# A change to a kernel

A Trainium2 kernel in Tile for eight cores. Each change is traced through the code before it is run; then its result is given, and at the end why.

## The inputs

From the reference program:

~~~python
kernel_name = 'mk_flamingo_gated_d1_seqx_r4_a3a7af'
~~~

The reference program's inputs, by name, type and shape, before any split over the cores:

~~~text
x: bfloat16 [16, 256, 256]
ctx_1024: bfloat16 [16, 256, 256]
g_xattn: bfloat16 [1]
g_ffn: bfloat16 [1]
L0_xattn_wq: bfloat16 [256, 256]
L0_xattn_wk: bfloat16 [256, 256]
L0_xattn_wv: bfloat16 [256, 256]
L0_ffn_Wg: bfloat16 [8, 256]
L0_ffn_W1: bfloat16 [8, 704, 256]
L0_ffn_W2: bfloat16 [8, 704, 256]
L0_ffn_W3: bfloat16 [8, 256, 704]
~~~

## The kernel

This version passes the check below.

~~~python
import concourse.bass as bass
from concourse import mybir
from concourse.dve_ops import TENSOR_MUL_SAT, TENSOR_SCALAR_MUL_SAT
from concourse.libnrt import ArmIdentity, fabric_of
F32 = mybir.dt.float32
BF = mybir.dt.bfloat16
FH = mybir.dt.float16
I32 = mybir.dt.int32
U32 = mybir.dt.uint32
AF = mybir.ActivationFunctionType
ALU = mybir.AluOpType
AX = mybir.AxisListType
ET = mybir.EngineType
GROUPS = [list(range(8))]
BIG = 3.0e38
def input_shard_spec():
    ax = ("core_a", "core_b", "hbm")
    return {
        "x": (ax, None, None),
        "ctx_1024": (ax, None, None),
        "L0_ffn_W1": (ax, None, None),
        "L0_ffn_W2": (ax, None, None),
        "L0_ffn_W3": (ax, None, None),
    }
def chip_arms():
    arms = {}
    for k in range(128):
        a = ArmIdentity(k, n=128)
        arms[a.logical] = a
    return arms
def kernel(tc, ins, outs):
    nc = tc.nc
    x_d, c_d = ins["x"], ins["ctx_1024"]
    w1_d, w2_d, w3_d = ins["L0_ffn_W1"], ins["L0_ffn_W2"], ins["L0_ffn_W3"]
    out_d = outs[0]
    V, A, G, T, SP = nc.vector, nc.scalar, nc.gpsimd, nc.tensor, nc.sync
    arms, fab = chip_arms(), fabric_of(None)
    def root_of(arm):
        t = arms[arm.logical - arm.logical % 8].pa
        return t, fab.reachable_engines(arm.pa.rid, arm.pa.se_id, t.rid, t.se_id)
    with tc.sbuf_pool(name="sb", bufs=1) as sb, tc.psum_pool(name="ps", bufs=1) as pp:
        def tl(name, shape, dt, **kw):
            return sb.tile(shape, dt, name=name, **kw)
        bank = [pp.tile([128, 512], F32, name=f"bank{i}") for i in range(8)]
        def bv(i, dt=F32):
            return bank[i][:] if dt == F32 else bank[i][:].bitcast(dt)
        cyc = [0, 1, 2, 3, 4, 5]
        def nxt():
            i = cyc.pop(0)
            cyc.append(i)
            return i
        with tc.manual_schedule(engines={ET.PE, ET.Activation, ET.DVE, ET.Pool}):
            wc = tl("wc", [128, 11, 256], BF, tag="r3")
            w3 = tl("w3", [128, 2, 704], BF, tag="r0")
            gx = tl("gx", [128, 2], BF)
            wg = tl("wg", [8, 256], BF)
            def warm(n, i=None):
                for _ in range(n):
                    T.matmul(bv(7)[:, 64:512] if i is None else bv(i), lhsT=zz[:, 0:128], rhs=zz[:, 0:448 if i is None else 512], start=True, stop=True)
            wqk = tl("wqk", [128, 3, 2, 256], BF, tag="r2")
            xb = tl("xb", [128, 2, 2, 256], BF)
            cb = tl("cb", [128, 2, 2, 256], BF)
            SP.dma_start(out=wc[:, 1:6, :], in_=w1_d[0, 0:640, :].rearrange("(p j) d -> p j d", j=5))
            A.dma_start(out=wg[:], in_=ins["L0_ffn_Wg"][:, :])
            for i, nm in ((0, "L0_xattn_wq"), (1, "L0_xattn_wk")):
                (SP, A)[i].dma_start(out=wqk[:, i, :, :], in_=ins[nm][:, :].rearrange("(t p) h -> p t h", p=128))
            SP.dma_start(out=cb[:].rearrange("p b j d -> p b (j d)"), in_=c_d[:, :, :].rearrange("b (p j) d -> p b (j d)", j=2))
            A.dma_start(out=xb[:].rearrange("p b j d -> p b (j d)"), in_=x_d[:, :, :].rearrange("b (p j) d -> p b (j d)", j=2))
            SP.dma_start(out=wc[:, 6:11, :], in_=w2_d[0, 0:640, :].rearrange("(p j) d -> p j d", j=5))
            A.dma_start(out=wqk[:, 2, :, :], in_=ins["L0_xattn_wv"][:, :].rearrange("(t p) h -> p t h", p=128))
            SP.dma_start(out=w3[:], in_=w3_d[0, :, :].rearrange("(t p) h -> p t h", p=128))
            cs, xs = [cb[:, b] for b in range(2)], [xb[:, b] for b in range(2)]
            idb = tl("idb", [128, 128], BF)
            idh = tl("idh", [128, 128], FH)
            ones = tl("ones", [128, 128], BF)
            tri = tl("tri", [128, 128], BF)
            io256 = tl("io256", [128, 256], BF)
            io512 = tl("io512", [128, 512], FH)
            io8 = tl("io8", [128, 8], F32)
            iof = tl("iof", [128, 512], F32, tag="q1")
            zz = tl("zz", [128, 512], BF)
            mh = tl("mh", [128, 4], F32)
            z8 = tl("z8", [128, 8], F32)
            ci = tl("ci", [128, 4], I32)
            wT = tl("wT", [128, 22, 128], BF)
            w3T = tl("w3T", [128, 6, 2, 128], BF)
            WT1 = tl("WT1", [128, 8, 1536], BF)
            WT2 = tl("WT2", [128, 8, 1280], BF)
            W3 = tl("W3", [128, 8, 1536], BF)
            ev = tl("ev", [128, 8, 2, 2, 256], BF)
            V.memset(zz[:], 0.0)
            V.memset(mh[:], -0.5)
            V.memset(z8[:], 0.0)
            for i, v in enumerate((1, 2, 256, 768)):
                V.memset(ci[:, i:i + 1], v)
            dum = tl("dum", [128, 2], F32)
            A.activation(out=dum[:], in_=mh[:, 0:2], func=AF.Tanh)
            G.memset(ones[:], 1.0)
            G.affine_select(out=idb[:], in_=ones[:], compare_op=ALU.is_equal, fill=0.0, base=0,
                            pattern=[[1, 128]], channel_multiplier=-1)
            G.dma_start(out=wc[0:64, 0, :], in_=w1_d[0, 640:704, :])
            G.dma_start(out=wc[64:128, 0, :], in_=w2_d[0, 640:704, :])
            G.memset(w3T[64:128, 5, :, :], 0.0)
            G.dma_start(out=gx[:, 0:1], in_=ins["g_xattn"][:].unsqueeze(0).broadcast_to([128, 1]))
            G.dma_start(out=gx[:, 1:2], in_=ins["g_ffn"][:].unsqueeze(0).broadcast_to([128, 1]))
            G.tensor_copy(out=idh[:], in_=idb[:])
            G.affine_select(out=tri[:], in_=ones[:], compare_op=ALU.is_ge, fill=0.0, base=0,
                            pattern=[[1, 128]], channel_multiplier=-1)
            for i in range(6):
                T.matmul(bv(i), lhsT=zz[:, 0:128], rhs=zz[:], start=True, stop=True)
            why = "a group has 256 tokens and 512 pairs"
            _, cr = nc.values_load_multi_w_load_instructions(
                ci[0:1, 0:4], engines=(ET.Activation, ET.DVE, ET.PE), min_val=1, max_val=768, skip_runtime_bounds_check_because=why)
            c1, c2, c256, c768 = cr
            gs = tl("gs", [8, 1], F32)
            wgc = tl("wgc", [8, 256], BF)
            wgf = tl("wgf", [8, 256], F32)
            wgh = tl("wgh", [8, 2, 256], BF)
            wgT = tl("wgT", [128, 2, 2, 8], BF)
            A.activation(out=wgc[:], in_=wg[:], func=AF.Identity, scale=-1.0 / 256, accum_out=gs[:])
            A.activation(out=wgh[:, 0, :], in_=wg[:], func=AF.Identity, bias=gs[:])
            th = tl("th", [128, 2], F32)
            G.tensor_scalar(out=wgf[:], in0=wg[:], scalar1=gs[:], scalar2=None, op0=ALU.add)
            G.tensor_tensor(out=wgh[:, 1, :], in0=wgf[:], in1=wgh[:, 0, :], op=ALU.subtract)
            A.activation(out=th[:], in_=gx[:], func=AF.Tanh)
            wcoll = tc.collective(replica_groups=GROUPS, shared_outs=[WT1[:], WT2[:], W3[:]], sems=3, stream="w")
            wcc = wcoll.__enter__()
            def w_tr(blocks, p):
                for i, (t, j) in enumerate(blocks):
                    T.transpose(p[:, i * 128:(i + 1) * 128], wc[:, j, t * 128:(t + 1) * 128], idb[:])
            def w_out(eng, o0, n, p):
                eng(out=wT[:, o0:o0 + n, :].rearrange("p j q -> p (j q)"), in_=p[:, 0:n * 128])
            for t in range(2):
                w_tr([(t, j) for j in range(1, 6)], bv(t, BF))
                w_out(V.tensor_copy, 2 + t * 5, 5, bv(t, BF))
            wqkT = tl("wqkT", [128, 3, 2, 256], BF, tag="r1")
            cx = [tl(f"cx{b}", [128, 2, 2, 2, 128], BF) for b in range(2)]
            def tr_qkv(i, p):
                for ht in range(2):
                    for dt in range(2):
                        T.transpose(p[:, ht * 256 + dt * 128: ht * 256 + dt * 128 + 128],
                                    wqk[:, i, dt, ht * 128:(ht + 1) * 128], idb[:])
            def tr_cx(b, p):
                for w, src in enumerate((cs[b], xs[b])):
                    for dt in range(2):
                        for j in range(2):
                            o = ((w * 2 + dt) * 2 + j) * 128
                            T.transpose(p[:, o:o + 128], src[:, j, dt * 128:(dt + 1) * 128], idb[:])
            def cx_out(b, w, p):
                A.copy(out=cx[b][:, w, :, :, :].rearrange("p t j q -> p (t j q)"), in_=p[:, w * 512:w * 512 + 512])
            for i in (1, 0):
                tr_qkv(i, bv(2, BF)[:, i * 512:(i + 1) * 512])
            V.tensor_copy(out=wqkT[:, 0:2, :, :].rearrange("p i a b -> p (i a b)"), in_=bv(2, BF))
            w_tr([(0, 0), (1, 0)], bv(5, BF))
            w_out(A.copy, 0, 2, bv(5, BF))
            winc1 = wcc.remote_dma_broadcast_einops(
                WT1[:], wT[:, 0:12, :].rearrange("p j q -> p (j q)"), remote_sem=wcc.sems[0], repeat="R p f -> S p R f")
            G.memset(ev[:].rearrange("p a b c d -> p (a b c d)").bitcast(F32), 0.0)
            warm(1, 6)
            tr_cx(0, bv(3, BF))
            cx_out(0, 0, bv(3, BF))
            cx_out(0, 1, bv(3, BF))
            warm(1, 7)
            pm = [bv(m)[:, 0:256] for m in (1, 2)]
            for m in range(2):
                for k in range(2):
                    T.matmul(pm[m], lhsT=wqkT[:, 1, k, m * 128:(m + 1) * 128], rhs=wqkT[:, 0, k, :], start=k == 0, stop=k == 1)
            for hl in range(2):
                for dt in range(2):
                    T.transpose(bv(6, BF)[:, (hl * 2 + dt) * 8:(hl * 2 + dt) * 8 + 8], wgh[:, hl, dt * 128:(dt + 1) * 128], idb[0:8, 0:8])
            V.tensor_copy(out=wgT[:].rearrange("p a b c -> p (a b c)"), in_=bv(6, BF)[:, 0:32])
            w_tr([(0, j) for j in range(6, 11)], bv(0, BF))
            w_tr([(1, j) for j in range(6, 11)], bv(7, BF))
            tr_cx(1, bv(4, BF))
            tr_qkv(2, bv(5, BF)[:, 0:512])
            st = tl("st", [128, 4, 6], F32)
            mv = tl("mv", [128, 4, 2], F32)
            rs = tl("rs", [128, 4], F32)
            ms = tl("ms", [128, 2], F32)
            Mh = tl("Mh", [128, 2, 2, 256], BF, tag="q0")
            def x_stat(*qs):
                for q in qs:
                    V.bn_stats(out=st[:, q, :], in_=xs[q // 2][:, q % 2, :])
            def x_agg(b):
                for q in (b * 2, b * 2 + 1):
                    V.bn_aggr(out=mv[:, q, :], in_=st[:, q, :])
            def x_rs(b):
                r = rs[:, b * 2:b * 2 + 2]
                V.tensor_scalar(out=r, in0=mv[:, b * 2:b * 2 + 2, 1], scalar1=1e-5, scalar2=None, op0=ALU.add)
                G.tensor_tensor(out=r, in0=r, in1=mh[:, 0:2], op=ALU.pow)
            for m in range(2):
                V.tensor_reduce(out=ms[:, m:m + 1], in_=pm[m], axis=AX.X, op=ALU.add)
            V.tensor_scalar(out=ms[:], in0=ms[:], scalar1=-1.0 / 256, scalar2=None, op0=ALU.mult)
            for m in range(2):
                A.activation(out=Mh[:, 0, m, :], in_=pm[m], func=AF.Identity, bias=ms[:, m:m + 1])
            w_out(V.tensor_copy, 12, 5, bv(0, BF))
            for m in range(2):
                V.scalar_tensor_tensor(out=Mh[:, 1, m, :], in0=pm[m], scalar=ms[:, m:m + 1],
                                       in1=Mh[:, 0, m, :], op0=ALU.add, op1=ALU.subtract)
            cx_out(1, 0, bv(4, BF))
            A.copy(out=wqkT[:, 2, :, :].rearrange("p a b -> p (a b)"), in_=bv(5, BF)[:, 0:512])
            w_out(A.copy, 17, 5, bv(7, BF))
            winc2 = wcc.remote_dma_broadcast_einops(
                WT2[:], wT[:, 12:22, :].rearrange("p j q -> p (j q)"), remote_sem=wcc.sems[1], repeat="R p f -> S p R f")
            x_stat(0, 1)
            x_agg(0)
            x_rs(0)
            GW = [tl(f"GW{b}", [128, 2, 2, 256], BF) for b in range(2)]
            vv = [tl(f"vv{b}", [128, 2, 256], FH) for b in range(2)]
            pGv = []
            for b in range(2):
                pG = bv((0, 5)[b])
                for m in range(2):
                    n = 0
                    for hl in range(2):
                        for k in range(2):
                            T.matmul(pG[:, m * 256:(m + 1) * 256], lhsT=Mh[:, hl, k, m * 128:(m + 1) * 128],
                                     rhs=cx[b][:, 0, k, :, :].rearrange("p j q -> p (j q)"), start=n == 0, stop=n == 3)
                            n += 1
                pGv.append(pG.rearrange("p (m d) -> p m d", m=2))
                A.copy(out=GW[b][:, 0, :, :], in_=pGv[b])
                if b == 0:
                    cx_out(1, 1, bv(4, BF))
            def gw_lo(b):
                V.tensor_tensor(out=GW[b][:, 1, :, :], in0=pGv[b], in1=GW[b][:, 0, :, :], op=ALU.subtract)
            gw_lo(0)
            Pt = [tl(f"P{b}", [128, 2, 256], FH) for b in range(2)]
            nb = [tl(f"nb{b}", [128, 2], F32) for b in range(2)]
            sm = [tl(f"sm{b}", [128, 2], F32) for b in range(2)]
            wu = tl("wu", [128, 2, 16], BF)
            vw = [tl(f"vw{b}", [128, 2, 2, 8], FH) for b in range(2)]
            def logits(b):
                pl = [bv(i)[:, 0:256] for i in ((1, 2), (5, 0))[b]]
                for hl in range(2):
                    for j in range(2):
                        for k in range(2):
                            T.matmul(pl[j], lhsT=cx[b][:, 1, k, j, :], rhs=GW[b][:, hl, k, :], start=hl + k == 0, stop=hl + k == 2)
                return pl
            def s_red(b, pl, j):
                V.tensor_reduce(out=nb[b][:, j:j + 1], in_=pl[j], axis=AX.X, op=ALU.max)
            def s_exp(b, pl, j):
                V.scalar_tensor_tensor(out=nb[b][:, j:j + 1], in0=nb[b][:, j:j + 1], scalar=-1.0,
                                       in1=rs[:, b * 2 + j:b * 2 + j + 1], op0=ALU.mult, op1=ALU.mult)
                A.activation(out=Pt[b][:, j, :], in_=pl[j], func=AF.Exp, bias=nb[b][:, j:j + 1],
                             scale=rs[:, b * 2 + j:b * 2 + j + 1], accum_out=sm[b][:, j:j + 1])
            def vw_evac(b):
                ps = bv(6 + b)
                V.tensor_copy(out=vw[b][:, 0, :, :].rearrange("p j e -> p (j e)"), in_=ps[:, 0:16])
                V.tensor_tensor(out=vw[b][:, 1, :, :].rearrange("p j e -> p (j e)"), in0=ps[:, 0:16],
                                in1=vw[b][:, 0, :, :].rearrange("p j e -> p (j e)"), op=ALU.subtract)
            pu = bv(6)[:, 128:144]
            for m in range(2):
                n = 0
                for k in range(2):
                    for hl in range(2):
                        T.matmul(pu[:, m * 8:m * 8 + 8], lhsT=wqkT[:, 2, k, m * 128:(m + 1) * 128], rhs=wgT[:, hl, k, :],
                                 start=n == 0, stop=n == 3)
                        n += 1
            V.tensor_copy(out=wu[:, 0, :], in_=pu)
            V.tensor_tensor(out=wu[:, 1, :], in0=pu, in1=wu[:, 0, :], op=ALU.subtract)
            x_stat(2, 3)
            pl0 = logits(0)
            s_red(0, pl0, 0)
            s_red(0, pl0, 1)
            s_exp(0, pl0, 0)
            s_exp(0, pl0, 1)
            gw_lo(1)
            x_agg(1)
            x_rs(1)
            G.iota(iof[:], pattern=[[1, 512]], base=1, channel_multiplier=0,
                   allow_small_or_imprecise_dtypes=True)
            G.tensor_scalar(out=io8[:], in0=iof[:, 0:8], scalar1=-1.0, scalar2=None, op0=ALU.add)
            G.tensor_copy(out=io256[:], in_=iof[:, 0:256])
            G.tensor_copy(out=io512[:], in_=iof[:])
            pv = [bv(3 + b) for b in range(2)]
            for b in range(2):
                for j in range(2):
                    for k in range(2):
                        T.matmul(pv[b][:, j * 256:(j + 1) * 256], lhsT=cx[b][:, 0, k, j, :], rhs=wqk[:, 2, k, :], start=k == 0, stop=k == 1)
            def vv_out(b):
                A.copy(out=vv[b][:].rearrange("p j d -> p (j d)"), in_=pv[b])
            vv_out(0)
            for b in range(2):
                ps = bv(6 + b)
                for j in range(2):
                    n = 0
                    for k in range(2):
                        for hl in range(2):
                            T.matmul(ps[:, j * 8:j * 8 + 8], lhsT=cx[b][:, 0, k, j, :], rhs=wu[:, hl, k * 8:k * 8 + 8], start=n == 0, stop=n == 3)
                            n += 1
            pl1 = logits(1)
            w3p, w3q = bv(4, BF), bv(1, BF)[:, 0:512]
            def w3_tr(js):
                for j in js:
                    for dt in range(2):
                        o = (j * 2 + dt) * 128
                        if j < 4:
                            T.transpose(w3p[:, o:o + 128], w3[:, dt, 0:640].rearrange("p (q j) -> p j q", j=5)[:, j, :], idb[:])
                        elif j == 4:
                            T.transpose(w3q[:, o - 1024:o - 896], w3[:, dt, 0:640].rearrange("p (q j) -> p j q", j=5)[:, j, :], idb[:])
                        else:
                            T.transpose(w3q[0:64, o - 1024:o - 896], w3[:, dt, 640:704], idb[:])
            def w3_out(a, n, eng):
                if a < 4:
                    eng(out=w3T[:, a:a + n, :, :].rearrange("p j t q -> p (j t q)"), in_=w3p[:, a * 256:(a + n) * 256])
                else:
                    eng(out=w3T[:, 4, :, :].rearrange("p t q -> p (t q)"), in_=w3q[:, 0:256])
                    eng(out=w3T[0:64, 5, :, :].rearrange("p t q -> p (t q)"), in_=w3q[0:64, 256:512])
            def w3_send():
                wi = wcc.remote_dma_broadcast_einops(
                    W3[:], w3T[:].rearrange("p j t q -> p (j t q)"), remote_sem=wcc.sems[2], repeat="R p f -> S p R f")
                wcc.wait_inc(wcc.sems[0], winc1, acquire=[WT1[:]])
                wcc.wait_inc(wcc.sems[1], winc2, acquire=[WT2[:]])
                wcc.wait_inc(wcc.sems[2], wi, acquire=[W3[:]])
                wcoll.__exit__(None, None, None)
            PT = [tl(f"PT{b}", [128, 2, 2, 128], FH) for b in range(2)]
            x1 = [tl(f"x1_{b}", [128, 2, 256], F32) for b in range(2)]
            xtb = [tl(f"xtb{b}", [128, 2, 256], BF) for b in range(2)]
            S = [tl(f"S{b}", [128, 2, 8, 256], BF) for b in range(2)]
            rank = [tl(f"rank{b}", [128, 24], F32) for b in range(2)]
            oh = [tl(f"oh{b}", [128, 2, 2, 8], BF) for b in range(2)]
            wts = [tl(f"wts{b}", [128, 2, 2], F32) for b in range(2)]
            po_ = [None, None]
            mx8 = [tl(f"mx8{b}", [128, 2, 8], F32) for b in range(2)]
            ix8 = [tl(f"ix8{b}", [128, 2, 8], U32) for b in range(2)]
            msk = [tl(f"msk{b}", [128, 2, 8], BF) for b in range(2)]
            posm = [tl(f"posm{b}", [128, 2, 8], F32) for b in range(2)]
            st2 = [tl(f"st2{b}", [128, 2, 6], F32) for b in range(2)]
            mv2 = [tl(f"mv2{b}", [128, 2, 2], F32) for b in range(2)]
            rs2 = [tl(f"rs2{b}", [128, 2], F32) for b in range(2)]
            nbm = [tl(f"nbm{b}", [128, 2], F32) for b in range(2)]
            nbi = [tl(f"nbi{b}", [128, 2, 8], I32) for b in range(2)]
            bas = [tl(f"bas{b}", [128, 8], F32) for b in range(2)]
            def st_scale(b, j):
                V.reciprocal(out=sm[b][:, j:j + 1], in_=sm[b][:, j:j + 1])
                V.tensor_scalar(out=Pt[b][:, j, :], in0=Pt[b][:, j, :], scalar1=sm[b][:, j:j + 1], scalar2=th[:, 0:1],
                                op0=ALU.mult, op1=ALU.mult)
            pPT = [[bv(i, FH)[:, 0:256] for i in q] for q in ((1, 2), (2, 0))]
            def st_tr(b, j):
                for kt in range(2):
                    T.transpose(pPT[b][j][:, kt * 128:kt * 128 + 128], Pt[b][:, j, kt * 128:(kt + 1) * 128], idh[:])
            def st_pt(b, j, eng):
                eng(out=PT[b][:, j, :, :].rearrange("p a c -> p (a c)"), in_=pPT[b][j])
            def st_pv(b):
                po = bv((3, 5)[b]).rearrange("p (j d) -> p j d", j=2)
                po_[b] = po
                ps = bv(6 + b)
                for j in range(2):
                    o = ps[:, 16 + j * 8:24 + j * 8]
                    n = 0
                    for k in range(2):
                        for hl in range(2):
                            T.matmul(o, lhsT=cx[b][:, 1, k, j, :], rhs=wgT[:, hl, k, :], start=n == 0, stop=False)
                            n += 1
                    for kt in range(2):
                        for hl in range(2):
                            n += 1
                            T.matmul(o, lhsT=PT[b][:, j, kt, :], rhs=vw[b][:, hl, kt, :], start=False, stop=n == 8)
                for j in range(2):
                    T.matmul(po[:, j, :], lhsT=idb[:], rhs=xs[b][:, j, :], start=True, stop=False)
                    for kt in range(2):
                        T.matmul(po[:, j, :], lhsT=PT[b][:, j, kt, :], rhs=vv[b][:, kt, :], start=False, stop=kt == 1)
            def st_top(b):
                ps = bv(6 + b)
                for j in range(2):
                    V.max(out=mx8[b][:, j, :], in_=ps[:, 16 + j * 8:24 + j * 8])
                for j in range(2):
                    V.max_index(out=ix8[b][:, j, :], in_max=mx8[b][:, j, :], in_values=ps[:, 16 + j * 8:24 + j * 8])
            def st_oh(b):
                V.tensor_tensor(out=oh[b][:], in0=io8[:].unsqueeze(1).unsqueeze(1).broadcast_to([128, 2, 2, 8]),
                                in1=ix8[b][:, :, 0:2].unsqueeze(3).broadcast_to([128, 2, 2, 8]), op=ALU.is_equal)
                V.tensor_tensor(out=msk[b][:], in0=oh[b][:, :, 0, :], in1=oh[b][:, :, 1, :], op=ALU.add)
            def st_rank(b):
                ps = bv(6 + b)
                T.matmul(ps[:, 32:40], lhsT=tri[:], rhs=msk[b][:, 0, :], start=True, stop=True)
                T.matmul(ps[:, 40:48], lhsT=tri[:], rhs=msk[b][:, 1, :], start=True, stop=False)
                T.matmul(ps[:, 40:48], lhsT=ones[:], rhs=msk[b][:, 0, :], start=False, stop=True)
                for j in range(2):
                    T.matmul(ps[:, 48:56], lhsT=ones[:], rhs=msk[b][:, j, :], start=j == 0, stop=j == 1)
            def st_stat(b):
                for j in range(2):
                    V.bn_stats(out=st2[b][:, j, :], in_=po_[b][:, j, :])
            def st_agg(b):
                for j in range(2):
                    V.bn_aggr(out=mv2[b][:, j, :], in_=st2[b][:, j, :])
                V.tensor_scalar(out=rs2[b][:], in0=mv2[b][:, :, 1], scalar1=1e-5, scalar2=None, op0=ALU.add)
                G.tensor_tensor(out=rs2[b][:], in0=rs2[b][:], in1=mh[:, 0:2], op=ALU.pow)
            def st_pos(b):
                ps = bv(6 + b)
                V.tensor_tensor(out=posm[b][:], in0=ps[:, 32:48].rearrange("p (j e) -> p j e", j=2), in1=msk[b][:], op=ALU.mult)
                V.tensor_scalar(out=nbi[b][:, 0, :], in0=ps[:, 48:56], scalar1=1.0, scalar2=None, op0=ALU.max)
            def st_rcopy(b):
                A.copy(out=rank[b][:], in_=bv(6 + b)[:, 32:56])
            def st_nbm(b):
                V.scalar_tensor_tensor(out=nbm[b][:], in0=mv2[b][:, :, 0], scalar=-1.0, in1=rs2[b][:], op0=ALU.mult, op1=ALU.mult)
            def st_xtb(b, js=(0, 1)):
                for j in js:
                    if b:
                        V.tensor_scalar(out=xtb[b][:, j, :], in0=po_[b][:, j, :], scalar1=rs2[b][:, j:j + 1], scalar2=nbm[b][:, j:j + 1],
                                        op0=ALU.mult, op1=ALU.add)
                    else:
                        A.activation(out=xtb[b][:, j, :], in_=po_[b][:, j, :], func=AF.Identity, bias=nbm[b][:, j:j + 1], scale=rs2[b][:, j:j + 1])
            def st_x1(b):
                A.copy(out=x1[b][:], in_=po_[b])
            def st_bas(b):
                cnt = rank[b][:, 16:24]
                V.tensor_tensor_scan(out=bas[b][:], data0=cnt, data1=z8[:], initial=0.0, op0=ALU.add, op1=ALU.add)
                V.tensor_tensor(out=bas[b][:], in0=bas[b][:], in1=cnt, op=ALU.subtract)
                V.tensor_copy(out=nbi[b][:, 1, :], in_=bas[b][:])
                V.scalar_tensor_tensor(out=wts[b][:], in0=mx8[b][:, :, 0:2], scalar=th[:, 1:2],
                                       in1=rs2[b][:].unsqueeze(2).broadcast_to([128, 2, 2]), op0=ALU.mult, op1=ALU.mult)
            def st_S(b, eng, es):
                for e in es:
                    for j in range(2):
                        eng.tensor_scalar(out=S[b][:, j, e, :], in0=io256[:], scalar1=posm[b][:, j, e:e + 1], scalar2=None, op0=ALU.is_equal)
            def load_regs(b, row, engines, lo, hi):
                r = []
                for i in range(2):
                    _, q = nc.values_load_multi_w_load_instructions(
                        nbi[b][0:1, row, i * 4:i * 4 + 4], engines=engines, min_val=lo, max_val=hi, skip_runtime_bounds_check_because=why)
                    r += list(q)
                return r
            def set_shapes(b, en):
                n = load_regs(b, 0, (en.engine,), 1, 256)
                for i in (0, 4):
                    if en is T:
                        T.move_shape([T.shape_register(b * 8 + i + q) for q in range(4)],
                                     [[(c1, n[i + q]), (c1, c1), (c1, c1), (c1, c1)] for q in range(4)])
                    else:
                        en.move_shape([en.shape_register(b * 16 + i + q) for q in range(4)],
                                      [[(c1, n[i + q]), (c256, c2), (c1, c1), (c1, c1)] for q in range(4)])
                        en.move_shape([en.shape_register(b * 16 + 8 + i + q) for q in range(4)],
                                      [[(c1, n[i + q]), (c768, c2), (c1, c1), (c1, c1)] for q in range(4)])
            hp = [tl(f"h{e}", [128, 6, 3, 256], BF, tag=f"r{e}") for e in range(4)]
            hs = [hp[e // 3][:, :, e % 3, :] for e in range(12)]
            yT = [tl(f"yT{b}", [128, 2, 768], BF) for b in range(2)]
            Sw = [tl(f"Sw{b}", [128, 2, 2, 512], BF, tag="Sw") for b in range(2)]
            swT = [tl(f"swT{b}", [128, 4, 2, 128], BF, tag=f"q{b}") for b in range(2)]
            yv = [tl(f"yv{b}", [128, 4, 256], BF) for b in range(2)]
            pos = [tl(f"pos{b}", [128, 2, 2], F32) for b in range(2)]
            tmp = tl("tmp", [128, 2, 2, 8], F32)
            xgs = {}
            def gather(g, e, bk=None, full=False):
                Rn = T.shape_register(g * 8 + e)
                p = bv(nxt() if bk is None else bk).rearrange("p (t n) -> p t n", t=2)
                for dt in range(2):
                    for j in range(2):
                        T.matmul(p[:, dt, :].shape_from_register(Rn), lhsT=xtb[g][:, j, dt * 128:(dt + 1) * 128],
                                 rhs=S[g][:, j, e, :].shape_from_register(Rn), start=j == 0, stop=j == 1)
                xg = tl("xg", [128, 2, 256], BF, tag="xg", bufs=8)
                R = A.shape_register(g * 16 + e)
                if full:
                    A.copy(out=xg[:], in_=p)
                else:
                    A.activation(out=xg[:].shape_from_register(R), in_=p.shape_from_register(R), func=AF.Copy)
                xgs[g, e] = xg
            def ffn_m(g, e, up):
                Rn = T.shape_register(g * 8 + e)
                xg = xgs[g, e]
                h = hs[(g * 8 + e) % 12]
                for pr in range(3):
                    p = bv(nxt()).rearrange("p (q n) -> p q n", q=2)
                    for q in range(2):
                        i = pr * 2 + q
                        for k in range(2):
                            if i == 5:
                                lw = WT1[:, e, k * 128 + 64 * up:k * 128 + 64 * up + 128]
                            elif up:
                                lw = WT2[:, e, (k * 5 + i) * 128:(k * 5 + i + 1) * 128]
                            else:
                                lw = WT1[:, e, (2 + k * 5 + i) * 128:(3 + k * 5 + i) * 128]
                            T.matmul(p[:, q, :].shape_from_register(Rn), lhsT=lw, rhs=xg[:, k, :].shape_from_register(Rn), start=k == 0, stop=k == 1)
                    hv = h[:, pr * 2:pr * 2 + 2, 0:256]
                    if up:
                        R2 = V.shape_register(g * 16 + 8 + e)
                        V.custom_op(TENSOR_MUL_SAT, out=hv.shape_from_register(R2), in0=p.shape_from_register(V.shape_register(g * 16 + e)),
                                    in1=hv.shape_from_register(R2), s0=BIG, s1=-BIG)
                    else:
                        A.activation(out=hv.shape_from_register(A.shape_register(g * 16 + 8 + e)),
                                     in_=p.shape_from_register(A.shape_register(g * 16 + e)), func=AF.Silu)
            def gate(g, e):
                ffn_m(g, e, 0)
            def up(g, e):
                ffn_m(g, e, 1)
            ysem = tc.alloc_semaphore("ysem")
            def ffn_b(g, es, base):
                for e in es:
                    Rn = T.shape_register(g * 8 + e)
                    Wv = W3[:, e, :].rearrange("p (j t q) -> p j t q", t=2, q=128)
                    i = nxt()
                    p = bv(i).rearrange("p (t n) -> p t n", t=2)
                    for dt in range(2):
                        for blk in range(6):
                            T.matmul(p[:, dt, :].shape_from_register(Rn), lhsT=Wv[:, blk, dt, :],
                                     rhs=hs[(g * 8 + e) % 12][:, blk, 0:256].shape_from_register(Rn), start=blk == 0, stop=blk == 5)
                    with tc.tile_critical(name="y_out", done={(ysem, 1): [bank[i], yT[g]]}):
                        V.custom_op(TENSOR_SCALAR_MUL_SAT, out=yT[g][:, :, bass.ds(base[e], 256)].shape_from_register(V.shape_register(g * 16 + 8 + e)),
                                    in0=p.shape_from_register(V.shape_register(g * 16 + e)),
                                    s0=1.0, s1=1.0, imm2=BIG).then_inc(ysem, 1)
            def sw_pos(g):
                t = rank[g][:, 0:16].rearrange("p (j e) -> p j e", j=2)
                V.tensor_tensor(out=t, in0=t, in1=bas[g][:].unsqueeze(1).broadcast_to([128, 2, 8]), op=ALU.add)
                V.tensor_tensor(out=tmp[:], in0=t.unsqueeze(2).broadcast_to([128, 2, 2, 8]), in1=oh[g][:], op=ALU.mult)
                V.tensor_reduce(out=pos[g][:], in_=tmp[:], axis=AX.X, op=ALU.add)
            def sw_build(g, j):
                for k in range(2):
                    V.tensor_scalar(out=Sw[g][:, k, j, :], in0=io512[:], scalar1=pos[g][:, j, k:k + 1], scalar2=wts[g][:, j, k:k + 1],
                                    op0=ALU.is_equal, op1=ALU.mult)
            def sw_tr(g, engs):
                for hf in range(2):
                    p = bv(nxt())
                    for s in range(2):
                        for j in range(2):
                            c = (s * 2 + j) * 128
                            for k in range(2):
                                T.matmul(p[:, c:c + 128], lhsT=Sw[g][:, k, j, (hf * 2 + s) * 128:(hf * 2 + s + 1) * 128], rhs=idb[:],
                                         start=k == 0, stop=k == 1)
                    engs[hf](out=swT[g][:, hf * 2:hf * 2 + 2, :, :].rearrange("p a b c -> p (a b c)"), in_=p)
            def y_tr(g):
                for hf in range(2):
                    p = bv(nxt(), BF)[:, 0:512]
                    for s in range(2):
                        for dt in range(2):
                            T.transpose(p[:, (s * 2 + dt) * 128:(s * 2 + dt + 1) * 128],
                                        yT[g][:, dt, (hf * 2 + s) * 128:(hf * 2 + s + 1) * 128], idb[:])
                    (A.copy if hf == 0 else V.tensor_copy)(out=yv[g][:, hf * 2:hf * 2 + 2, :].rearrange("p a b -> p (a b)"), in_=p)
            def combine(g, j):
                po = bv(nxt())[:, 0:256]
                for s in range(4):
                    T.matmul(po, lhsT=swT[g][:, s, j, :], rhs=yv[g][:, s, :], start=s == 0, stop=s == 3)
                res = tl(f"res{g}_{j}", [128, 256], BF)
                V.tensor_tensor(out=res[:], in0=po, in1=x1[g][:, j, :], op=ALU.add)
                return res
            ov = out_d[:, :, :].rearrange("(r b) (p j) d -> b j p r d", b=2, j=2)
            def send(g, pieces):
                res = [combine(g, j) for j in range(2)]
                for arm in tc.SwitchCoreId([ET.Pool], n=128):
                    r = arm.logical % 8
                    t, m = root_of(arm)
                    for j, p0, p1, sem in pieces:
                        cc.remote_dma(ev[p0:p1, r, g, j, :], res[j][p0:p1, :], remote_sem=cc.sems[sem],
                                      pid=t.pnc, routing_id=t.rid, dma_engine_mask=m)
                    if r == 0:
                        tot = sum(bin(root_of(arms[arm.logical + q])[1]).count("1") for q in range(8))
                        for j, p0, p1, sem in pieces:
                            cc.wait_inc(cc.sems[sem], tot, acquire=[ev[p0:p1, :, g, j, :]])
                for j, p0, p1, sem in pieces:
                    SP.dma_start(out=ov[g, j][p0:p1], in_=ev[p0:p1, :, g, j, :])
            st_scale(0, 0)
            st_tr(0, 0)
            st_pt(0, 0, A.copy)
            st_scale(0, 1)
            vw_evac(0)
            st_tr(0, 1)
            st_pt(0, 1, A.copy)
            vv_out(1)
            s_red(1, pl1, 0)
            s_red(1, pl1, 1)
            s_exp(1, pl1, 0)
            s_exp(1, pl1, 1)
            vw_evac(1)
            A.activation(out=dum[:], in_=th[:], func=AF.Silu)
            st_pv(0)
            st_top(0)
            st_oh(0)
            w3_tr(range(6))
            st_rank(0)
            st_stat(0)
            st_agg(0)
            warm(5)
            st_pos(0)
            st_S(0, V, (0,))
            st_S(0, G, (4,))
            set_shapes(0, T)
            w3_out(0, 2, A.copy)
            st_rcopy(0)
            st_nbm(0)
            st_xtb(0)
            set_shapes(0, A)
            st_scale(1, 0)
            st_scale(1, 1)
            st_S(0, V, (1,))
            warm(2)
            for j in range(2):
                st_tr(1, j)
                st_pt(1, j, V.tensor_copy)
            w3_out(2, 2, A.copy)
            warm(2)
            gather(0, 0, 6)
            gather(0, 1, 2)
            w3_out(4, 2, A.copy)
            st_S(0, V, (2, 3))
            st_S(0, G, (5,))
            w3_send()
            st_S(0, G, (6,))
            set_shapes(0, V)
            cyc[:] = [0, 4, 1, 6, 2]
            gate(0, 0)
            gather(0, 2)
            st_pv(1)
            st_top(1)
            st_oh(1)
            st_stat(1)
            st_agg(1)
            st_S(0, G, (7,))
            gate(0, 1)
            gather(0, 3)
            st_rank(1)
            st_x1(0)
            cyc.append(3)
            up(0, 0)
            st_pos(1)
            st_S(1, G, (0, 2, 4, 6, 7))
            gate(0, 2)
            gather(0, 4)
            st_nbm(1)
            st_rcopy(1)
            up(0, 1)
            cyc.append(7)
            gate(0, 3)
            st_xtb(1)
            gather(0, 5)
            st_bas(0)
            up(0, 2)
            gate(0, 4)
            st_x1(1)
            cyc.append(5)
            gather(0, 6)
            sw_pos(0)
            up(0, 3)
            gate(0, 5)
            gather(0, 7)
            st_S(1, V, (1,))
            up(0, 4)
            gate(0, 6)
            sw_build(0, 0)
            up(0, 5)
            gate(0, 7)
            sw_build(0, 1)
            up(0, 6)
            set_shapes(1, T)
            set_shapes(1, A)
            up(0, 7)
            gather(1, 0)
            gather(1, 1)
            set_shapes(1, V)
            sw_tr(0, (A.copy, A.copy))
            gate(1, 0)
            st_S(1, V, (3,))
            gate(1, 1)
            gather(1, 2)
            up(1, 0)
            gate(1, 2)
            gather(1, 3)
            up(1, 1)
            gate(1, 3)
            base = load_regs(0, 1, (ET.DVE,), 0, 512)
            up(1, 2)
            up(1, 3)
            st_S(1, V, (5,))
            ffn_b(0, (0, 1), base)
            st_bas(1)
            gather(1, 4)
            ffn_b(0, (2, 3), base)
            gate(1, 4)
            gather(1, 5)
            ffn_b(0, (4, 5), base)
            gate(1, 5)
            ffn_b(0, (6, 7), base)
            with tc.collective(replica_groups=GROUPS, shared_outs=[ev[:]], sems=6, stream="o") as cc:
                up(1, 4)
                gather(1, 6)
                y_tr(0)
                up(1, 5)
                gate(1, 6)
                gather(1, 7)
                sw_pos(1)
                up(1, 6)
                send(0, ((0, 0, 128, 0), (1, 0, 128, 1)))
                gate(1, 7)
                sw_build(1, 0)
                sw_build(1, 1)
                base = load_regs(1, 1, (ET.DVE,), 0, 512)
                up(1, 7)
                ffn_b(1, (0, 1, 2, 3), base)
                sw_tr(1, (A.copy, A.copy))
                ffn_b(1, (4, 5, 6, 7), base)
                warm(3, nxt())
                y_tr(1)
                warm(2, nxt())
                send(1, ((0, 0, 64, 2), (0, 64, 128, 3), (1, 0, 64, 4), (1, 64, 128, 5)))
~~~

## The check

Each version is built for the chip and then run in the instruction-level simulator with its race detector on. The run must end, and the outputs must be finite and agree with the reference within bounds. A version can fail by a data race, a semaphore race, a deadlock, NaN or inf, wrong values, a read of memory that it has not written, or a refusal by the build. The simulator fills memory that was never written with NaN and refuses most reads of bytes that still belong to an earlier tile. Tile gives a tile its slot at its first write; tiles of one tag take their slots in the order in which the code first writes them, while other ready work may be reordered; a deadlock over slots is found when the kernel is built.

## Change 1, to the kernel above

~~~diff
--- before.py
+++ after.py
@@ -356,6 +356,8 @@
                         for hl in range(2):
                             n += 1
                             T.matmul(o, lhsT=PT[b][:, j, kt, :], rhs=vw[b][:, hl, kt, :], start=False, stop=n == 8)
+            def st_pvo(b):
+                po = po_[b]
                 for j in range(2):
                     T.matmul(po[:, j, :], lhsT=idb[:], rhs=xs[b][:, j, :], start=True, stop=False)
                     for kt in range(2):
@@ -395,11 +397,7 @@
                 V.scalar_tensor_tensor(out=nbm[b][:], in0=mv2[b][:, :, 0], scalar=-1.0, in1=rs2[b][:], op0=ALU.mult, op1=ALU.mult)
             def st_xtb(b, js=(0, 1)):
                 for j in js:
-                    if b:
-                        V.tensor_scalar(out=xtb[b][:, j, :], in0=po_[b][:, j, :], scalar1=rs2[b][:, j:j + 1], scalar2=nbm[b][:, j:j + 1],
-                                        op0=ALU.mult, op1=ALU.add)
-                    else:
-                        A.activation(out=xtb[b][:, j, :], in_=po_[b][:, j, :], func=AF.Identity, bias=nbm[b][:, j:j + 1], scale=rs2[b][:, j:j + 1])
+                    A.activation(out=xtb[b][:, j, :], in_=po_[b][:, j, :], func=AF.Identity, bias=nbm[b][:, j:j + 1], scale=rs2[b][:, j:j + 1])
             def st_x1(b):
                 A.copy(out=x1[b][:], in_=po_[b])
             def st_bas(b):
@@ -561,6 +559,7 @@
             vw_evac(1)
             A.activation(out=dum[:], in_=th[:], func=AF.Silu)
             st_pv(0)
+            st_pvo(0)
             st_top(0)
             st_oh(0)
             w3_tr(range(6))
@@ -588,93 +587,92 @@
             warm(2)
             gather(0, 0, 6)
             gather(0, 1, 2)
-            w3_out(4, 2, A.copy)
             st_S(0, V, (2, 3))
             st_S(0, G, (5,))
+            st_pv(1)
+            st_top(1)
+            cyc[:] = [0, 4, 6, 2, 1]
+            gate(0, 0)
+            w3_out(4, 2, A.copy)
             w3_send()
             st_S(0, G, (6,))
+            gather(0, 2)
+            st_pvo(1)
+            st_oh(1)
             set_shapes(0, V)
-            cyc[:] = [0, 4, 1, 6, 2]
-            gate(0, 0)
-            gather(0, 2)
-            st_pv(1)
-            st_top(1)
-            st_oh(1)
             st_stat(1)
             st_agg(1)
             st_S(0, G, (7,))
+            st_rank(1)
             gate(0, 1)
             gather(0, 3)
-            st_rank(1)
             st_x1(0)
             cyc.append(3)
+            st_pos(1)
+            st_S(1, G, (0, 1, 2, 4, 5, 6, 7))
             up(0, 0)
-            st_pos(1)
-            st_S(1, G, (0, 2, 4, 6, 7))
+            st_nbm(1)
+            st_rcopy(1)
             gate(0, 2)
             gather(0, 4)
-            st_nbm(1)
-            st_rcopy(1)
+            cyc.append(7)
+            st_xtb(1)
             up(0, 1)
-            cyc.append(7)
             gate(0, 3)
-            st_xtb(1)
             gather(0, 5)
-            st_bas(0)
             up(0, 2)
-            gate(0, 4)
             st_x1(1)
             cyc.append(5)
+            gate(0, 4)
             gather(0, 6)
-            sw_pos(0)
+            st_bas(0)
             up(0, 3)
             gate(0, 5)
             gather(0, 7)
-            st_S(1, V, (1,))
             up(0, 4)
             gate(0, 6)
-            sw_build(0, 0)
             up(0, 5)
             gate(0, 7)
-            sw_build(0, 1)
             up(0, 6)
             set_shapes(1, T)
             set_shapes(1, A)
+            gather(1, 0)
             up(0, 7)
-            gather(1, 0)
             gather(1, 1)
             set_shapes(1, V)
-            sw_tr(0, (A.copy, A.copy))
             gate(1, 0)
-            st_S(1, V, (3,))
             gate(1, 1)
             gather(1, 2)
             up(1, 0)
+            st_S(1, V, (3,))
             gate(1, 2)
+            up(1, 1)
             gather(1, 3)
-            up(1, 1)
+            up(1, 2)
             gate(1, 3)
+            gather(1, 4)
+            up(1, 3)
             base = load_regs(0, 1, (ET.DVE,), 0, 512)
-            up(1, 2)
-            up(1, 3)
-            st_S(1, V, (5,))
             ffn_b(0, (0, 1), base)
-            st_bas(1)
-            gather(1, 4)
+            sw_pos(0)
             ffn_b(0, (2, 3), base)
+            sw_build(0, 0)
             gate(1, 4)
             gather(1, 5)
             ffn_b(0, (4, 5), base)
+            sw_build(0, 1)
             gate(1, 5)
+            gather(1, 6)
             ffn_b(0, (6, 7), base)
+            st_bas(1)
+            up(1, 4)
+            sw_tr(0, (A.copy, A.copy))
+            sw_pos(1)
             with tc.collective(replica_groups=GROUPS, shared_outs=[ev[:]], sems=6, stream="o") as cc:
-                up(1, 4)
-                gather(1, 6)
+                gate(1, 6)
+                gather(1, 7)
                 y_tr(0)
                 up(1, 5)
-                gate(1, 6)
-                gather(1, 7)
-                sw_pos(1)
                 up(1, 6)
                 send(0, ((0, 0, 128, 0), (1, 0, 128, 1)))
                 gate(1, 7)
~~~

### Trace

1. The hunks, in order.
- Hunk 1 splits `st_pv`. The `ps` matmuls (bank 6+b, columns 16..31) stay, and the `po` matmuls (bank 3 or 5) become `st_pvo(b)`, which reads `po_[b]`.
- Hunk 2 puts `st_xtb` on ScalarE for both b.
- Hunk 3 adds `st_pvo(0)`.
- Hunk 4 reorders the main sequence. `st_pv(1)`, `st_top(1)`, a new `cyc[:] = [0, 4, 6, 2, 1]` and `gate(0, 0)` now precede `w3_out(4, 2, A.copy)` and `w3_send()`. `st_S(1, ...)` is split as Pool 0,1,2,4,5,6,7 and Vector 3. The `sw_*`, `st_bas`, `gather` and `up` calls move. Touched: all banks, tags xg, Sw, q0, r0..r3, and the received buffers `WT1`, `WT2`, `W3`.

2. The split and `po_`. `po_[b] = po` stays inside `st_pv`, and `st_pvo` reads it later. `st_pv(0)` comes just before `st_pvo(0)`, and `st_pv(1)` stands well before `st_pvo(1)`, so neither reads `None`. Bank 5 for b=1 last held `pl1[0]`. Its readers `s_red(1, pl1, 0)` and `s_exp(1, pl1, 0)` are traced earlier. The first matmul into each half has `start=True`; the two halves are closed one after the other (j=0 ends with `stop=kt == 1`). `st_stat(1)`, the first reader, follows `st_pvo(1)`. Closed.

3. `st_xtb(1)` on ScalarE. The operands are PSUM bank 5 in, bf16 SBUF out, bias and scale as [128,1] fp32 columns. ACTIVATE takes per-partition pointers for both, so this is legal. `nbm[1]` is written by `st_nbm(1)`, and `rs2[1]` by `st_agg(1)`, both earlier. The first use of `xtb[1]` is `gather(1, 0)`, later. Closed.

4. The first bank cycle. `cyc` = [0,4,6,2,1]. `gate(0, 0)` draws 0, 4, 6.
- Bank 0 last held `pPT[1][1]`, read by `st_pt(1, 1)`, traced before.
- Bank 4 held `w3p`, whose last read is `w3_out(2, 2, A.copy)`, before.
- Bank 6 held `gather(0, 0, 6)`, evacuated by its own activation.

`gather(0, 2)` draws 2, free since `gather(0, 1, 2)` was evacuated. `gate(0, 1)` draws 1, 0, 4; bank 1 held `w3q`, and `w3_out(4, 2)` now stands before it. Leaving bank 1 at the end of the list is what makes the delayed evacuation safe. No bank fault.

5. Inputs of `gate(0, 0)`. It calls `ffn_m(0, 0, 0)`, whose first trip is pr=0, q=0, i=0, k=0, with `lw = WT1[:, e, (2 + k * 5 + i) * 128:...]`, that is `WT1[:, 0, 256:384]`. The middle trip i=3, k=1 reads `WT1[:, 0, 1280:1408]`; the last, i=5, k=1, reads `WT1[:, 0, 128:256]`. Who writes these bytes? No local engine does. `wcc.remote_dma_broadcast_einops(WT1[:], wT[:, 0:12, :]...)` runs on every core, and slot R=0 of `WT1` is filled by core 0's broadcast. On the other seven cores it is a remote DMA write.

6. What orders that write before the read? The arrival is signalled on `wcc.sems[0]`, and the only wait is `wcc.wait_inc(wcc.sems[0], winc1, acquire=[WT1[:]])`, inside `w3_send`. In the old order `w3_send()` stood before `gate(0, 0)`, so the matmuls depended on the acquire. In the new order the lines read:
`gate(0, 0)`
`w3_out(4, 2, A.copy)`
`w3_send()`.
The acquire is traced after the matmuls. Tile makes dependencies from access order, so the acquire can at most be ordered behind these reads, the wrong direction.

7. Could another edge close it? `gate(0, 0)` waits for `xgs[0, 0]` (`gather(0, 0, 6)`), for bank evacuations and for the local shape registers. All of them trace to local data: `xtb[0]`, `S[0]`, `nbi[0]`. None waits on a peer. The enter of `wcoll` comes before any broadcast, so it cannot mean arrival. Even if the local broadcast instruction counted as a writer of `WT1`, its completion on core 3 says nothing of core 0's data reaching core 3. The Trainium skill's DMA page says the ordering available is the completion semaphore at its full increment; the PE has no such wait here. No line closes the question.

8. How it shows. The broadcast starts early, so in simulated time the bytes may well have landed by then, giving right values. The race detector looks for an ordering, not for luck: a remote DMA write into `WT1[:, 0, :]` and a PE read of it, unordered. If the data were late, the read would find never-written NaN bytes. Whether the builder itself objects to touching `shared_outs` before an acquire is not in the printed lines.

9. Later reads of weights. `gate(0, 1)`, `up(0, 0)` and `ffn_b` all follow `w3_send()`, so `WT2` and `W3` are acquired first. The fault is confined to `gate(0, 0)`.

10. Banks added later. `cyc.append(3)` follows `st_x1(0)`, the last reader of bank 3. `cyc.append(7)` follows `st_pos(1)` and `st_rcopy(1)`. `cyc.append(5)` follows `st_xtb(1)` and `st_x1(1)`. All three are in order.

11. S and slots. `S[1]` planes 0,1,2,4,5,6,7 come from Pool and 3 from Vector before `gather(1, 3)`: eight planes. The tag xg has 8 buffers; `gather(1, 0)` is the ninth and needs `xgs[0, 0]` finished, whose last reader `up(0, 0)` is earlier; `gather(1, 4)` needs (0,4), last read in `up(0, 4)`. `gate(1, 4)` writes `hs[0]` after `ffn_b(0, (0, 1))`; `gate(1, 6)` writes `hs[2]` after `ffn_b(0, (2, 3))`. The hidden-tile order holds.

12. Combine data. `st_bas(0)` precedes `load_regs(0, 1, ...)` and `sw_pos(0)`; `st_bas(1)` precedes `sw_pos(1)`. `sw_build(0, 1)` precedes `sw_tr(0, ...)`, which precedes `sw_build(1, 0)`, so the single Sw slot passes on cleanly.

13. Weighing. The rest of the reorder holds together; the one fault is `gate(0, 0)` reading received weights before their acquire, on every schedule. The likeliest first report is an unordered remote write and PE read of `WT1`. A NaN or never-written read, or a builder refusal, are the lesser alternatives.

Verdict before the run: it fails with a data race (chance of passing: 6 in 100).

### Result

The version failed with a data race.

~~~text
concourse.bass_interp.WorkerRaceCondition: Worker process crashed during simulation: 1 (exit code 1), 2 (exit code 1), 3 (exit code 1), 6 (exit code 1), 7 (exit code 1), 8 (exit code 1)
Worker 1 raised bass_rust.RaceCondition: Multi-core race on WT1_140: prior op issued by core 0, current op issued by core 0 (detected on core 0)
READ(WT1_140) without proper synchronization with prior op WRITE(WT1_140) that updates collective_0_88 to 4, but this READ only waited on collective_0_88 >= 0.
Prior Instruction I-220 :  PL RemoteDMABroadcastHostgenTriggerAnt wait:S[monotonic_255]>=R[Pool_monotonic_255_cnt] out=[dt.bfloat16@WT1_140_set:[[12288, 128], [1, 12288]]] in=[dt.bfloat16@wT_138_set:[[2816, 128], [1, 1536]]] contiguous_bytes=3072 remote_sem=101 remote_sem_name=collective_0_88 local_sem_update=SyncUpdate(sync_type='semaphore', id=134, ant_name='DMAHOSTGEN1_88', update_mode='sem-add-imm', update_value=16, update_reg=None) src_stride_d=0 src_stride_i=262144 src_stride_j=0 dst_stride_s=3072 dst_stride_i=262144 dst_stride_j=0 dim_i=128 dim_j=1 dst_shared=False cce=0 cce_dtype=0 rep [cut]
Current Instruction I-3040 :  PE Ldweights wait:S[DMAHOSTGEN1_88]>=16 in=[dt.bfloat16@WT1_140_set+256:[[12288, 128], [1, 128]]] tile_size=(128, 128) tile_position=(0, 0)  layer=timed_kernel
Prior Instruction Traceback:
File "kernel.py", line 156, in kernel
winc1 = wcc.remote_dma_broadcast_einops(
Current Instruction Traceback:
File "kernel.py", line 595, in kernel
gate(0, 0
~~~

## Trying a fix

Step 6 found it. I-3040, the `Ldweights` from `gate(0, 0)` at `WT1_140_set+256`, waits for `DMAHOSTGEN1_88` at 16, the sender's local count; I-220 raises `collective_0_88`, awaited only `>= 0`. The `WT1` acquire must precede `gate(0, 0)`, without moving `w3_send()` or its evacuation.

~~~diff
--- before.py
+++ after.py
@@ -310,5 +310,4 @@
                 wi = wcc.remote_dma_broadcast_einops(
                     W3[:], w3T[:].rearrange("p j t q -> p (j t q)"), remote_sem=wcc.sems[2], repeat="R p f -> S p R f")
-                wcc.wait_inc(wcc.sems[0], winc1, acquire=[WT1[:]])
                 wcc.wait_inc(wcc.sems[1], winc2, acquire=[WT2[:]])
                 wcc.wait_inc(wcc.sems[2], wi, acquire=[W3[:]])
@@ -593,4 +592,5 @@
             st_top(1)
             cyc[:] = [0, 4, 6, 2, 1]
+            wcc.wait_inc(wcc.sems[0], winc1, acquire=[WT1[:]])
             gate(0, 0)
             w3_out(4, 2, A.copy)
~~~

Every read of `WT1` now follows its acquire; `WT2` and `W3` are still first read after `w3_send()`. The declaration holds no engine, and the `WT1` broadcasts on all cores precede `gate(0, 0)`, so the wait closes no cycle with the later `W3` broadcast. The count is still announced once. The remaining risk is a fault in the long reorder that the race hid; banks, slots and shape registers recount cleanly. Chance of passing: 87 in 100.

The patched version passed the check.

The run confirms that the acquire of `WT1` before `gate(0, 0)` removes the race, and that no second fault stops the version; the patched version was not run on a chip. The patch cures the fault and adds no more order than these reads need. `gate(0, 0)` stays ahead of `w3_out(4, 2, A.copy)` and `w3_send()`, so nothing of the change is given up. No further read of received weights before its acquire stands in the code.

## Why change 1 failed

The deciding rule is settled from the tools' source: `wait_inc` executes nothing by default, and of this core's accesses of the `acquire=` buffers only the later ones wait for the count. Before the change, `w3_send()` stood ahead of `gate(0, 0)` and gave these reads that wait.

On a chip the order of change 1 could do harm, since a core may load slot 0's weights before core 0's push lands there. The Trainium skill's DMA page makes full completion the ordering.

The trace in hindsight. The verdict before the run was right, and so was the forecast of the try. Steps 5 to 7 decided it and hold: the read of `WT1`, the moved acquire, and no other edge that means arrival. The printed report is for core 0 and its own push. Step 7's remark on the local broadcast instruction speaks of core 3 and another core's data, and its list of waits leaves out the one on `DMAHOSTGEN1_88`; that wait was there, and even for core 0's own push it did not count as arrival. Step 8 left open whether the builder objects; the run reached simulation, so it did not. Its case of late data was not run. The clean findings of steps 2 to 4 and 9 to 12 agree with the pass of the patched version, which keeps that order.

To carry over. When a compute call that reads the destination of a broadcast that pushes, like these `repeat=` ones, is moved earlier, check that the `wait_inc` naming that buffer in `acquire=` still stands before it in the code, because accesses ahead of it do not wait; for such a push the sender's local completion does not stand for arrival.
